# A change to a kernel

A Trainium2 kernel in raw Bass. Each change is traced through the code before it is run; then its result is given, and at the end why.

## The inputs

From the reference program:

~~~python
kernel_name = 'mk_gnn_ffn_d2_gnn_r32_04d515'
~~~

The reference program's inputs, by name, type and shape:

~~~text
x: float32 [256, 512]
src: int32 [8192]
dst: int32 [8192]
edge_type_2: int32 [8192]
edge_weight: float32 [8192]
L0_gnn_emb_1: float32 [512, 128]
L0_gnn_emb_2: float32 [512, 128]
L0_gnn_alpha_p: float32 [1]
L0_gnn_beta_p: float32 [1]
L0_ffn_router_w: float32 [16, 512]
L0_ffn_gate_w: float32 [16, 512, 1024]
L0_ffn_up_w: float32 [16, 512, 1024]
L0_ffn_down_w: float32 [16, 1024, 512]
L1_gnn_basis1: float32 [30, 512, 512]
L1_gnn_att1: float32 [2, 30]
L1_gnn_gate_w1: float32 [2, 512, 1]
L1_gnn_root1: float32 [512, 512]
L1_gnn_bias1: float32 [512]
L1_gnn_basis2: float32 [30, 512, 512]
L1_gnn_att2: float32 [2, 30]
L1_gnn_gate_w2: float32 [2, 512, 1]
L1_gnn_root2: float32 [512, 512]
L1_gnn_bias2: float32 [512]
L1_ffn_Wr: float32 [512, 8]
L1_ffn_W1: float32 [8, 512, 64]
L1_ffn_b1: float32 [8, 64]
L1_ffn_W2: float32 [8, 64, 512]
L1_ffn_b2: float32 [8, 512]
~~~

## The kernel

This version passes the check below. Parts that the changes do not touch are left out, as marked.

~~~python
from contextlib import ExitStack
import concourse.bass as bass
from concourse import mybir
F32 = mybir.dt.float32
BF16 = mybir.dt.bfloat16
I32 = mybir.dt.int32
ALU = mybir.AluOpType
ACT = mybir.ActivationFunctionType
AX = mybir.AxisListType
P = 128
N = 256
NT = N // P
H = 512
HC = H // P
E_EDGES = 8192
ECH = E_EDGES // P
ITERS = 5
NE, FF = 16, 1024
CAP = 64
NB = 30
BK = [P, P, P, (NB - 24) * 16]
BG = len(BK)
WC = H // 64
EARLY = 2
LATE_END = WC - 2
EPAIRS = 3
EPC = 12
EFIRST = ECH - 2 * EPC * (EPAIRS - 1)
E2, F2, C2 = 8, 64, 128
EPS = 1e-5
CPE = ECH // NE
PACK = 2 * (2 * CPE * P)
ROUND = 1.5 * 2**23
CONST = {}
_at = 0
for _name, _n in (("iota", N), ("ident", P), ("before", P), ("ones", P), ("diag16", 16), ("block16", 8),
                  ("regroup", P),
                  ("earlier_expert", NE * NE), ("slots", 2 * CAP), ("tie_order", NT * N)):
    CONST[_name] = (_at, _at + _n)
    _at += _n
NCONST = _at
LIMIT = CAP
def wait(eng, sem, value):
    if not (isinstance(value, int) and value <= 0):
        eng.wait_ge(sem, value)
class Chain:
    def __init__(self, eng, sem, base=0):
        self.eng, self.sem, self.base, self.n = eng, sem, base, 0
    def link(self, ins):
        self.n += 1
        ins.then_inc(self.sem, 1)
        self.eng.wait_ge(self.sem, self.base + self.n)
def build(nc, x_d, src_d, dst_d, type_d, ew_d, emb1_d, emb2_d, alpha_d, beta_d, rw_d, gate_d, up_d, down_d,
          basis1_d, att1_d, gw1_d, root1_d, bias1_d, basis2_d, att2_d, gw2_d, root2_d, bias2_d,
          wr_d, w1_d, b1_d, w2_d, b2_d, const_d, out_d):
    with ExitStack() as ctx:
        def sb(name, shape, dt=F32):
            return ctx.enter_context(nc.sbuf_tensor(name, shape, dt))
        def sem(name):
            return ctx.enter_context(nc.semaphore(name))
        bank = [ctx.enter_context(nc.psum_tensor(f"bank{i}", [P, 512], F32)) for i in range(8)]
        ring = sb("ring", [P, 6, 4096])
        wcomb = sb("wcomb", [P, 2 * WC, H])
        const = sb("const", [P, NCONST])
        def cst(name):
            a, b = CONST[name]
            return const[:, a:b]
        ident = cst("ident")
        iota_b = sb("iota_b", [P, N], BF16)
        zero_b = sb("zero_b", [P, 512], BF16)
        x = sb("x", [P, NT, H])
        h = sb("h", [P, NT, H])
        hT = sb("hT", [P, HC, N])
        CT = sb("CT", [P, 2, NT, N])
        attw = [sb(f"attw{l}", [P, BG, 2, 16]) for l in range(2)]
        atts = sb("atts", [P, 2, BG, 2])
        wstage = sb("wstage", [P, 2, H])
        root = sb("root", [P, HC, H])
        attb = [sb(f"attb{l}", [P, 2, NB]) for l in range(2)]
        rwT = sb("rwT", [P, HC, NE])
        bias = [sb(f"bias{l}", [P, H]) for l in range(2)]
        stat = sb("stat", [P, NT, 6])
        mv = sb("mv", [P, NT, 2])
        rstd = sb("rstd", [P, NT])
        area = sb("area", [P, 4096 + 2048])
        small = sb("small", [P, 1024])
        NOH = 8
        onehot = area[:, 0:NOH * 5 * N // 2].bitcast(BF16).rearrange("p (q k n) -> p q k n", q=NOH, k=5)
        later = wcomb[:, WC + EARLY:, :].rearrange("p a n -> p (a n)")
        emb = later[:, 0:1024].rearrange("p (k c d) -> p k c d", k=2, c=HC)
        sim_e = later[:, 1024:1536].rearrange("p (t s) -> p t s", t=NT)
        lrelu = later[:, 1536:2048].rearrange("p (t s) -> p t s", t=NT)
        x12T = later[:, 2048:2560]
        gate_w = later[:, 0:2048].rearrange("p (l r n) -> p l r n", l=2, r=2)
        count_1, count_0 = later[:, 2048:2560], later[:, 2560:3072]
        V = area[:, 0:512].rearrange("p (t s) -> p t s", t=NT)
        VT = area[:, 512:1024].rearrange("p (t s) -> p t s", t=NT)
        inb = area[:, 1024:2048].rearrange("p (t n) -> p t n", t=NT)
        out5 = area[:, 3072:5120].rearrange("p (q t n) -> p q t n", q=2, t=NT)
        xg = [area[:, 512 * q:512 * q + 256].rearrange("p (c s) -> p c s", c=HC) for q in range(2)]
        ST = [area[:, 512 * q + 256:512 * q + 512] for q in range(2)]
        S = [area[:, 1024 + 128 * q:1152 + 128 * q].rearrange("p (t s) -> p t s", t=NT) for q in range(2)]
        SW = [area[:, 1280 + 256 * q:1536 + 256 * q].rearrange("p (t s) -> p t s", t=NT) for q in range(2)]
        sg = area[:, 1792:2304]
        hid = [area[:, 2304 + 512 * q:2816 + 512 * q] for q in range(2)]
        hidT = [area[:, 3328 + 512 * q:3840 + 512 * q] for q in range(2)]
        y = [area[:, 4352 + 512 * q:4864 + 512 * q] for q in range(2)]
        count_onehot = area[:, 5376:5888].bitcast(BF16).rearrange("p (q k n) -> p q k n", q=2, k=2)
        gx = area[:, 0:2048].rearrange("p (r t n) -> p r t n", r=2, t=NT)
        gate_products = area[:, 4096:6144].rearrange("p (t r n) -> p t r n", t=NT, r=2)
        YT = area[:, 2048:4096].rearrange("p (c n) -> p c n", c=WC)
        act1 = area[:, 0:1024].rearrange("p (t n) -> p t n", t=NT)
        act1T = area[:, 1024:2048].rearrange("p (c n) -> p c n", c=HC)
        cmp = area[:, 2048:4096].bitcast(BF16).rearrange("p (t e s) -> p t e s", t=NT, e=E2)
        rw_sb = area[0:NE, 5632:6144]
        idx_i = sb("idx_i", [P, 3, ECH], I32)
        ew = sb("ew", [P, ECH])
        edge = sb("edge", [P, 7, ECH])
        wpart = sb("wpart", [P, 3, ECH], BF16)
        wr = sb("wr", [P, HC, E2])
        b1 = sb("b1", [P, E2 * F2])
        b2 = sb("b2", [E2, H])
        def sm(a, n=1):
            return small[:, a:a + n]
        alpha, beta = sm(0), sm(1)
        rmax, nmax, rsum, rinv, norm = (sm(2 + 2 * i, 2) for i in range(5))
        den, rden, ra, rb = (sm(12 + 2 * i, 2) for i in range(4))
        ab = sm(20)
        RL = sm(32, 32).rearrange("p (t e) -> p t e", t=NT)
        cmpg = sm(64, 512).rearrange("p (t a b) -> p t a b", t=NT, a=NE)
        rank = sm(576, 32).rearrange("p (t e) -> p t e", t=NT)
        mask = sm(608, 32).rearrange("p (t e) -> p t e", t=NT)
        rexp = sm(640, 32).rearrange("p (t e) -> p t e", t=NT)
        ce = sm(672, 32).rearrange("p (t e) -> p t e", t=NT)
        posm = sm(704, 32).rearrange("p (t e) -> p t e", t=NT)
        m1, s1, r1 = (sm(736 + 2 * i, 2) for i in range(3))
        gates = sm(744, 4)
        gate_logits = sm(752, 4)
        over = sm(848, 32).rearrange("p (t e) -> p t e", t=NT)
        attp = sm(64, 128).rearrange("p (l r b) -> p l r b", l=2, r=2)
        ce_over = sm(880, 32).rearrange("p (t e) -> p t e", t=NT)
        over_n = sm(912)
        spare = sm(1020)
        flag = sb("flag", [1, 1], I32)
        pmx, pnm, psum_, pinv = (small[0:E2, 748 + i:749 + i] for i in range(4))
        prow = sb("prow", [E2, N])
        PT = sb("PT", [E2, N])
        prob = sm(768, 16).rearrange("p (t e) -> p t e", t=NT)
        rank2 = sm(784, 16).rearrange("p (t e) -> p t e", t=NT)
        sel = sm(832, 16).rearrange("p (t e) -> p t e", t=NT)
        SLOT = [(4, 5, 0), (1, 2, 3)]
        LATE = [(4, 5), (4, 5), (0, 1), (4, 5)]
        late_bank = [bank[4], bank[4], bank[4], bank[3]]
        pair_basis = ring[:, 0:4, :].rearrange("p a n -> p (a n)")
        PAIR_BASES = ((0, 12), (12, 16), (16, 22), (22, NB))
        def w1v():
            return ring[:, 2, 0:2048].rearrange("p (c n) -> p c n", c=HC)
        def w2v():
            return ring[:, 2, 2048:4096].rearrange("p (c n) -> p c n", c=HC)
        ld_const, ld_x, ld_edges, ld_emb, ld_ab, ld_rw, ld_att, ld_bias, ld_root, ld_ffn = (
            sem(n) for n in ("ld_const", "ld_x", "ld_edges", "ld_emb", "ld_ab", "ld_rw", "ld_att", "ld_bias",
                             "ld_root", "ld_ffn"))
        basis_loaded = [sem(f"basis_loaded{q}") for q in range(2)]
        gate_loaded = [sem(f"gate_loaded{q}") for q in range(2)]
        up_loaded = [sem(f"up_loaded{q}") for q in range(2)]
        down_loaded = [sem(f"down_loaded{q}") for q in range(2)]
        ld_iota, ld_gates = sem("ld_iota"), [sem(f"ld_gates{l}") for l in range(2)]
        dve_chain = sem("dve_chain")
        zeros_set = sem("zeros_set")
        normed = sem("normed")
        var_ready, std_ready = sem("var_ready"), sem("std_ready")
        transposed = sem("transposed")
        hT_copied = sem("hT_copied")
        x12_done, x12_copied, logits_done, scaled_done, nmax_ready, exp_done = (
            sem(n) for n in ("x12_done", "x12_copied", "logits_done", "scaled_done", "nmax_ready", "exp_done"))
        rwT_done, rwT_copied = sem("rwT_done"), sem("rwT_copied")
        attw_ready = sem("attw_ready")
        onehot_ready, onehot_scaled, onehot_used = sem("onehot_ready"), sem("onehot_scaled"), sem("onehot_used")
        combined = [sem(f"combined{q}") for q in range(2)]
        wstaged = [sem(f"wstaged{q}") for q in range(2)]
        regrouped = [sem(f"regrouped{q}") for q in range(2)]
        wcopied = [sem(f"wcopied{q}") for q in range(2)]
        late_loaded = [sem(f"late_loaded{n}") for n in range(LATE_END - EARLY)]
        pair_loaded = [sem(f"pair_loaded{g}") for g in range(BG)]
        pair_added = sem("pair_added")
        late_combined, late_staged, late_regrouped, late_copied = (
            sem(n) for n in ("late_combined", "late_staged", "late_regrouped", "late_copied"))
        root_used = sem("root_used")
        ab_ready = sem("ab_ready")
        V_ready, VT_done, VT_copied = sem("V_ready"), sem("VT_done"), sem("VT_copied")
        count_ready, count_used, unpacked, counted = (
            sem(n) for n in ("count_ready", "count_used", "unpacked", "counted"))
        step_done, step_added = sem("step_done"), sem("step_added")
        router_done, rmax_ready, rexp_done, mask_ready, pos_done = (
            sem(n) for n in ("router_done", "rmax_ready", "rexp_done", "mask_ready", "pos_done"))
        S_ready, gathered, gather_copied = (sem(n) for n in ("S_ready", "gathered", "gather_copied"))
        gate_done, up_done, silu_done, hid_ready, hidT_done, hidT_copied, down_done, y_copied, scattered = (
            sem(n) for n in ("gate_done", "up_done", "silu_done", "hid_ready", "hidT_done", "hidT_copied",
                             "down_done", "y_copied", "scattered"))
        tile_0_scattered = sem("tile_0_scattered")
        glog_done, gate_sig, gx_ready, YT_done, YT_copied, rgcn_done = (
            sem(n) for n in ("glog_done", "gate_sig", "gx_ready", "YT_done", "YT_copied", "rgcn_done"))
        plog_done, pnm_ready, pexp_done, prow_ready, pt_done, prob_copied, pb_done, sel_ready, selT_done, \
            selT_copied, f1_done, f1_biased, gelu_done, act1_ready, a1T_done, a1T_copied, f2_done, x_final = (
                sem(n) for n in ("plog_done", "pnm_ready", "pexp_done", "prow_ready", "pt_done", "prob_copied",
                                 "pb_done", "sel_ready", "selT_done", "selT_copied", "f1_done",
                                 "f1_biased", "gelu_done", "act1_ready", "a1T_done", "a1T_copied", "f2_done",
                                 "x_final"))
        over_counted, over_summed, over_flag = sem("over_counted"), sem("over_summed"), sem("over_flag")
        rest_loaded, rest_gate_up, rest_silu, rest_hid, rest_hidT, rest_hidT_copied, rest_down, rest_added = (
            sem(n) for n in ("rest_loaded", "rest_gate_up", "rest_silu", "rest_hid", "rest_hidT", "rest_hidT_copied",
                             "rest_down", "rest_added"))
        stored = sem("stored")
        block = ctx.enter_context(nc.Block())
        def step_bank(k, t):
            return bank[((6, 7), (5, 0))[k % 2][t]][:]
        BASIS_DMAS = BG
        @block.sync
        def _(sp):
            def basis_chunk(basis_d, c, slots, loaded):
                for g in range(BG):
                    rows = basis_d[8 * g:8 * g + BK[g] // 16, bass.ds(c * 64, 64), :]
                    sp.dma_start(ring[0:BK[g], slots[g // 2], g % 2 * 4 * H:(g % 2 + 1) * 4 * H],
                                 rows.rearrange("b (i j) o -> b i (j o)", j=4)).then_inc(loaded, 16)
            for k, e_d in enumerate((src_d, dst_d, type_d)):
                sp.dma_start(idx_i[:, k], e_d.rearrange("(p c) -> p c", p=P)).then_inc(ld_edges, 16)
            sp.dma_start(ew[:], ew_d.rearrange("(p c) -> p c", p=P)).then_inc(ld_edges, 16)
            late_const = CONST["tie_order"][0]
            sp.dma_start(const[:, N:late_const], const_d[:, N:late_const]).then_inc(ld_const, 16)
            sp.dma_start(x[:], x_d.rearrange("(t p) n -> p t n", p=P)).then_inc(ld_x, 16)
            for k, e_d in enumerate((emb1_d, emb2_d)):
                sp.dma_start(emb[:, k], e_d.rearrange("(c p) d -> p c d", p=P)).then_inc(ld_emb, 16)
            for q in range(2):
                basis_chunk(basis1_d, q, (2 * q, 2 * q + 1), basis_loaded[q])
            with sp.Fori(1, WC // 2) as i:
                for q in range(2):
                    sp.wait_ge(combined[q], i)
                    basis_chunk(basis1_d, 2 * i + q, (2 * q, 2 * q + 1), basis_loaded[q])
            def expert_gate(e, q):
                sp.dma_start(ring[:, SLOT[q][0], :].rearrange("p (c f) -> p c f", c=HC),
                             gate_d[bass.ds(e, 1)].rearrange("e (c p) f -> p (e c) f", p=P)).then_inc(gate_loaded[q], 16)
            def expert_up(e, q):
                sp.dma_start(ring[:, SLOT[q][1], :].rearrange("p (c f) -> p c f", c=HC),
                             up_d[bass.ds(e, 1)].rearrange("e (c p) f -> p (e c) f", p=P)).then_inc(up_loaded[q], 16)
            def expert_down(e, q):
                sp.dma_start(ring[:, SLOT[q][2], :].rearrange("p (c n) -> p c n", c=FF // P),
                             down_d[bass.ds(e, 1)].rearrange("e (c p) n -> p (e c) n", p=P)).then_inc(down_loaded[q], 16)
# ... lines 248 to 311 left out
        def _(pool):
            pool.memset(zero_b[:], 0.0).then_inc(zeros_set, 1)
            pool.memset(CT[:], 0.0).then_inc(zeros_set, 1)
        @block.scalar
        def _(act):
# ... lines 317 to 322 left out
            def ln_sqrt(n, tiles=range(NT)):
                for t in tiles:
                    act.wait_ge(var_ready, NT * (n - 1) + t + 1)
                    act.activation(rstd[:, t:t + 1], rstd[:, t:t + 1], ACT.Sqrt).then_inc(std_ready, 1)
            def copy_hT(n, tiles=range(NT)):
                for t in tiles:
                    act.wait_ge(transposed, NT * (n - 1) + t + 1)
                    act.copy(hT[:, :, t * P:(t + 1) * P],
                             bank[5 + t][:].rearrange("p (c n) -> p c n", c=HC)).then_inc(hT_copied, 1)
            def scale_onehots(ch, k):
                act.wait_ge(onehot_ready, ch + 1)
                for m in (1, 2):
                    ins = act.mul(onehot[:, k, 2 + m], onehot[:, k, 1], edge[:, 4 + m, bass.ds(ch, 1)])
                ins.then_inc(onehot_scaled, 1)
            def stage(q, n):
                act.wait_ge(combined[q], n + 1)
                act.copy(wstage[:, q], bank[3 + q][:]).then_inc(wstaged[q], 1)
            def keep(q, n):
                act.wait_ge(regrouped[q], n + 1)
                act.copy(wcomb[:, bass.ds(n * 2 + q, 1), :].rearrange("p a n -> p (a n)"),
                         bank[3 + q][:]).then_inc(wcopied[q], 1)
            def weights_and_edges(i):
                for q in range(2):
                    for k in range(EPC):
                        scale_onehots(EFIRST + (2 * i - 2 + q) * EPC + k, (q * EPC + k) % NOH)
                    stage(q, i)
                    keep(1 - q, i - 1 + q)
# ... lines 350 to 382 left out
            def copy_gathered(e, q):
                act.wait_ge(gathered, e + 1)
                act.copy(area[:, 512 * q:512 * q + 512], bank[5][:]).then_inc(gather_copied, 1)
            def expert(e, q, last=False):
                act.wait_ge(gate_done, e + 1)
                wait(act, hid_ready, e)
                act.activation(sg, bank[2][:], ACT.Silu).then_inc(silu_done, 1)
                if not last:
                    copy_gathered(e + 1, 1 - q)
                act.wait_ge(hidT_done, e + 1)
                act.copy(hidT[q], bank[2][:]).then_inc(hidT_copied, 1)
                act.wait_ge(down_done, e + 1)
                act.copy(y[q], bank[4][:]).then_inc(y_copied, 1)
# ... lines 396 to 401 left out
            expert(NE - 2, 0)
            expert(NE - 1, 1, last=True)
            act.wait_ge(zeros_set, 1)
            act.activation(spare, zero_b[:, 0:1], ACT.Sqrt)
            act.wait_ge(scattered, NE)
            act.wait_ge(over_flag, 1)
# ... lines 408 to 412 left out
            def late_stage(n):
                act.wait_ge(late_combined, n + 1)
                act.copy(wstage[:, 0], late_bank[n][:]).then_inc(late_staged, 1)
            def late_keep(n):
                act.wait_ge(late_regrouped, n + 1)
                act.copy(wcomb[:, WC + EARLY + n], late_bank[n][:]).then_inc(late_copied, 1)
# ... lines 419 to 445 left out
            def copy_act1T(t):
                act.wait_ge(selT_done, t + 1)
                act.copy(PT[:, t * P:(t + 1) * P], bank[(7, 2)[t]][0:E2, 0:P]).then_inc(selT_copied, 1)
                act.wait_ge(a1T_done, t + 1)
                act.copy(act1T[:, :, t * P:(t + 1) * P],
                         bank[5 + t][:].rearrange("p (c n) -> p c n", c=HC)).then_inc(a1T_copied, 1)
# ... lines 452 to 456 left out
        def _(dve):
            chain = Chain(dve, dve_chain)
            link = chain.link
            def layer_norm(n, finish_x=None, tiles=range(NT)):
                for t in tiles:
                    if finish_x:
                        finish_x(t)
                    link(dve.bn_stats(stat[:, t], x[:, t]))
                    link(dve.bn_aggr(mv[:, t], stat[:, t]))
                    dve.tensor_scalar(rstd[:, t:t + 1], mv[:, t, 1:2], EPS, None, ALU.add).then_inc(var_ready, 1)
                    dve.wait_ge(std_ready, NT * (n - 1) + t + 1)
                    link(dve.reciprocal(rstd[:, t:t + 1], rstd[:, t:t + 1]))
                    dve.tensor_scalar(h[:, t], x[:, t], mv[:, t, 0:1], rstd[:, t:t + 1], ALU.subtract,
                                      ALU.mult).then_inc(normed, 1)
            def copy_hT(n, tiles=range(NT)):
                for t in tiles:
                    dve.wait_ge(transposed, NT * (n - 1) + t + 1)
                    dve.tensor_copy(hT[:, :, t * P:(t + 1) * P],
                                    bank[5 + t][:].rearrange("p (c n) -> p c n", c=HC)).then_inc(hT_copied, 1)
# ... lines 476 to 487 left out
            def edge_onehots(first, chunks, fresh=False):
                for k in chunks:
                    ch = first + k
                    col = [edge[:, m, bass.ds(ch, 1)] for m in range(5)]
                    b = k % NOH
                    if not fresh:
                        dve.wait_ge(onehot_used, ch - (NOH - 1))
                    dve.tensor_scalar(onehot[:, b, 1], iota_b[:], col[1], None, ALU.is_equal)
                    dve.tensor_scalar(onehot[:, b, 0], iota_b[:], col[0], None, ALU.is_equal)
                    dve.tensor_scalar(onehot[:, b, 2], iota_b[:], col[1], col[4], ALU.is_equal,
                                      ALU.mult).then_inc(onehot_ready, 1)
            edge_onehots(0, range(4), fresh=True)
            dve.wait_ge(ld_x, 16)
            layer_norm(1)
            copy_hT(1)
            edge_onehots(0, range(4, 8), fresh=True)
            dve.wait_ge(ld_const, 16)
            dve.wait_ge(ld_att, 32)
# ... lines 506 to 527 left out
            A = bank[0][:].rearrange("p (t s) -> p t s", t=NT)
# ... lines 529 to 554 left out
            link(dve.tensor_reduce(m1, RL, AX.X, ALU.max))
            dve.tensor_scalar(m1, m1, -1.0, None, ALU.mult).then_inc(rmax_ready, 1)
            eq = lrelu.rearrange("p t (a b) -> p t a b", a=NE)
            for t in range(NT):
                other = RL[:, t].unsqueeze(1).broadcast_to([P, NE, NE])
                own = RL[:, t].unsqueeze(2).broadcast_to([P, NE, NE])
                link(dve.tensor_tensor(cmpg[:, t], other, own, ALU.is_gt))
                link(dve.tensor_tensor(eq[:, t], other, own, ALU.is_equal))
                link(dve.tensor_tensor(eq[:, t], eq[:, t],
                                       cst("earlier_expert").rearrange("p (a b) -> p a b", a=NE), ALU.mult))
            link(dve.tensor_tensor(cmpg, cmpg, eq, ALU.add))
            link(dve.tensor_reduce(rank, cmpg, AX.X, ALU.add))
            dve.tensor_scalar(mask, rank, 1.5, None, ALU.is_lt).then_inc(mask_ready, 1)
            dve.wait_ge(mask_ready, 1)
            dve.wait_ge(rexp_done, NT)
            link(dve.tensor_tensor(rexp, rexp, mask, ALU.mult))
            link(dve.tensor_reduce(s1, rexp, AX.X, ALU.add))
            link(dve.reciprocal(r1, s1))
            for t in range(NT):
                link(dve.tensor_scalar(ce[:, t], rexp[:, t], r1[:, t:t + 1], None, ALU.mult))
            dve.wait_ge(pos_done, 1)
            pos = bank[7][:, 64:64 + NT * NE].rearrange("p (t e) -> p t e", t=NT)
            link(dve.scalar_tensor_tensor(posm, pos, 1.0, mask, ALU.add, ALU.mult))
            link(dve.tensor_scalar(posm, posm, -1.0, None, ALU.add))
            link(dve.tensor_scalar(over, posm, LIMIT - 0.5, None, ALU.is_ge))
            link(dve.tensor_tensor(ce_over, ce, over, ALU.mult))
            dve.tensor_reduce(over_n, over, AX.XY, ALU.add).then_inc(over_counted, 1)
            dve.wait_ge(over_summed, 1)
            dve.tensor_copy(flag[:], bank[7][0:1, 128:129]).then_inc(over_flag, 1)
            slots = cst("slots")
            def select(e, q):
                for t in range(NT):
                    dve.tensor_scalar(S[q][:, t], slots[:, 0:CAP], posm[:, t, bass.ds(e, 1)], None,
                                      ALU.is_equal).then_inc(S_ready, 1)
                    dve.tensor_scalar(SW[q][:, t], slots, posm[:, t, bass.ds(e, 1)], ce[:, t, bass.ds(e, 1)],
                                      ALU.is_equal, ALU.mult).then_inc(S_ready, 1)
            def count_onehots(ch, k):
                col = [edge[:, m, bass.ds(ch, 1)] for m in range(3)]
                wait(dve, count_used, ch - 1)
                dve.tensor_scalar(count_onehot[:, k, 0], iota_b[:], col[1], None, ALU.is_equal)
                dve.tensor_scalar(count_onehot[:, k, 1], iota_b[:], col[0], col[2], ALU.is_equal,
                                  ALU.mult).then_inc(count_ready, 1)
            def add_counts(e):
                dve.wait_ge(count_used, e * CPE)
                dve.tensor_scalar(count_1, bank[7][:], 1.0 / PACK, ROUND, ALU.mult, ALU.add).then_inc(unpacked, 1)
                dve.wait_ge(unpacked, e * 2 - 3)
                dve.tensor_scalar(count_1, count_1, -ROUND, None, ALU.add).then_inc(unpacked, 1)
                dve.wait_ge(unpacked, e * 2 - 2)
                dve.scalar_tensor_tensor(count_0, count_1, -float(PACK), bank[7][:], ALU.mult,
                                         ALU.add).then_inc(unpacked, 2)
                dve.wait_ge(unpacked, e * 2)
                for r, c in enumerate((count_0, count_1)):
                    total = CT[:, r].rearrange("p t s -> p (t s)")
                    dve.tensor_tensor(total, total, c, ALU.add).then_inc(counted, 1)
                dve.wait_ge(counted, e)
            def expert(e, q, first=False, last=False):
                if q == 0 and not first:
                    add_counts(e)
                for k in range(2):
                    count_onehots(e * CPE + k, k)
                if not last:
                    select(e + 1, 1 - q)
                dve.wait_ge(silu_done, e + 1)
                dve.wait_ge(up_done, e + 1)
                dve.tensor_tensor(hid[q], sg, bank[3][:], ALU.mult).then_inc(hid_ready, 1)
                for k in range(2, CPE):
                    count_onehots(e * CPE + k, k % 2)
            dve.wait_ge(zeros_set, 2)
            select(0, 0)
            expert(0, 0, first=True)
            expert(1, 1)
            with dve.Fori(1, NE // 2 - 1) as i:
                for q in range(2):
                    expert(2 * i + q, q)
            expert(NE - 2, 0)
            expert(NE - 1, 1, last=True)
            with dve.If(dve.value_load(flag[:], min_val=0, max_val=NT * P * NE) > 0):
                dve.tensor_copy(small[:, 1022:1023], over_n).then_inc(rest_added, 1)
                with dve.Fori(0, NE) as e:
                    for t in range(NT):
                        for f in range(2):
                            k = 2 * t + f
                            dve.wait_ge(rest_silu, e * 2 * NT + k + 1)
                            dve.tensor_tensor(hid[0], sg, bank[3][:], ALU.mult).then_inc(rest_hid, 1)
                            dve.wait_ge(rest_hidT, e * 2 * NT + k + 1)
                            dve.tensor_copy(hidT[0], bank[2][:]).then_inc(rest_hidT_copied, 1)
                        dve.wait_ge(rest_down, e * NT + t + 1)
                        dve.scalar_tensor_tensor(x[:, t], bank[4][:], ce_over[:, t, bass.ds(e, 1)], x[:, t],
                                                 ALU.mult, ALU.add).then_inc(rest_added, 1)
                dve.wait_ge(rest_added, NE * NT + 1)
            for t in range(NT):
                if t == 0:
                    dve.wait_ge(tile_0_scattered, 1)
                else:
                    dve.wait_ge(scattered, NE)
                layer_norm(3, lambda t: link(dve.tensor_tensor(x[:, t], x[:, t], bank[t][:], ALU.add)), tiles=(t,))
            pair_sum = [wcomb[:, 2 * WC - 2 + r] for r in range(2)]
            def gate_dots(l, t):
                dve.wait_ge(ld_gates[l], 16)
                wait(dve, glog_done, NT * l)
                dve.wait_ge(normed, NT * (2 + l) + t + 1)
                for r in range(2):
                    ins = dve.scalar_tensor_tensor(gate_products[:, t, r], h[:, t], 1.0, gate_w[:, l, r], ALU.mult, ALU.mult,
                                                   accum_out=gate_logits[:, 2 * t + r:2 * t + r + 1])
                ins.then_inc(glog_done, 1)
            for t in range(NT):
                gate_dots(0, t)
            def combine_pair(first, end):
                def add(b):
                    basis = pair_basis[:, bass.ds(b * H, H)]
                    for r in range(2):
                        a = attb[1][:, r, bass.ds(b, 1)]
                        if isinstance(b, int) and b == 0:
                            dve.tensor_scalar(pair_sum[r], basis, a, None, ALU.mult).then_inc(pair_added, 1)
                        else:
                            dve.wait_ge(pair_added, b * 2 + r - 1)
                            dve.scalar_tensor_tensor(pair_sum[r], basis, a, pair_sum[r], ALU.mult,
                                                     ALU.add).then_inc(pair_added, 1)
                for g in range(first // 8, (end + 7) // 8):
                    lo, hi = max(first, 8 * g), min(end, 8 * g + 8)
                    dve.wait_ge(pair_loaded[g], 16)
                    if lo == 0:
                        add(0)
                        lo = 1
                    with dve.Fori(lo, hi) as b:
                        add(b)
            for l in range(2):
                dve.wait_ge(gate_sig, l + 1)
                for t in range(NT):
                    dve.tensor_scalar(gx[:, 0, t], h[:, t], gates[:, 2 * t:2 * t + 1], None,
                                      ALU.mult).then_inc(gx_ready, 1)
                if l == 0:
                    add_counts(NE)
                    for t in range(NT):
                        combine_pair(*PAIR_BASES[t])
                        dve.wait_ge(rgcn_done, t + 1)
                        dve.wait_ge(gx_ready, 4)
                        dve.wait_ge(ld_bias, 16 * 2)
                        link(dve.tensor_tensor(h[:, t], bank[5 + t][:], bias[0][:], ALU.add))
                        dve.tensor_scalar(h[:, t], h[:, t], 0.0, None, ALU.max).then_inc(normed, 1)
                        gate_dots(1, t)
                    combine_pair(*PAIR_BASES[2])
            combine_pair(*PAIR_BASES[3])
            for t in range(NT):
                link(dve.tensor_tensor(x[:, t], x[:, t], bias[1][:], ALU.add))
            def second_layer(t):
                dve.wait_ge(rgcn_done, NT + t + 1)
                link(dve.tensor_tensor(x[:, t], x[:, t], bank[5 + t][:], ALU.add))
            for t in range(NT):
                layer_norm(4, second_layer, tiles=(t,))
            dve.wait_ge(ld_ffn, 16 * (5 + HC))
            def bias_f1(t):
                dve.wait_ge(f1_done, t + 1)
                dve.tensor_tensor(act1[:, t], bank[5 + t][:], b1[:], ALU.add).then_inc(f1_biased, 1)
            bias_f1(0)
            dve.wait_ge(plog_done, 1)
            link(dve.tensor_reduce(pmx, bank[7][0:E2, 0:N], AX.X, ALU.max))
            dve.tensor_scalar(pnm, pmx, -1.0, None, ALU.mult).then_inc(pnm_ready, 1)
            dve.wait_ge(pexp_done, 1)
            link(dve.reciprocal(pinv, psum_))
            dve.tensor_scalar(prow[:], prow[:], pinv, None, ALU.mult).then_inc(prow_ready, 1)
            dve.wait_ge(pt_done, 1)
            dve.tensor_copy(prob, bank[7][:, 256:256 + NT * E2].rearrange("p (t e) -> p t e", t=NT)).then_inc(prob_copied, 1)
            order = cst("tie_order").rearrange("p (t s) -> p t s", t=NT)
            for t in range(NT):
                for e in range(E2):
                    dve.wait_ge(pb_done, e // 2 + 1)
                    ins = dve.scalar_tensor_tensor(cmp[:, t, e], order[:, t], prob[:, t, e:e + 1],
                                                   bank[e // 2][:, (e % 2) * N:(e % 2) * N + N], ALU.mult, ALU.is_lt,
                                                   accum_out=rank2[:, t, e:e + 1])
                link(ins)
                link(dve.tensor_scalar(rank2[:, t], rank2[:, t], C2 - 0.5, None, ALU.is_lt))
                dve.tensor_tensor(sel[:, t], rank2[:, t], prob[:, t], ALU.mult).then_inc(sel_ready, 1)
                dve.wait_ge(sel_ready, t + 1)
                dve.wait_ge(gelu_done, t + 1)
                a = act1[:, t].rearrange("p (e f) -> p e f", e=E2)
                dve.tensor_tensor(a, a, sel[:, t].unsqueeze(2).broadcast_to([P, E2, F2]),
                                  ALU.mult).then_inc(act1_ready, 1)
                if t == 0:
                    bias_f1(1)
            for t in range(NT):
                dve.wait_ge(f2_done, t + 1)
                dve.tensor_tensor(x[:, t], x[:, t], bank[4 - t][:], ALU.add).then_inc(x_final, 1)
        @block.tensor
        def _(pe):
            def mm(out, lhsT, rhs, start, stop):
                return pe.matmul(out, lhsT, rhs, start=start, stop=stop, skip_group_check=True)
            def transpose_h(n, tiles=range(NT)):
                for t in tiles:
                    pe.wait_ge(normed, NT * (n - 1) + t + 1)
                    for c in range(HC):
                        ins = pe.transpose(bank[5 + t][:, c * P:(c + 1) * P], h[:, t, c * P:(c + 1) * P], ident)
                    ins.then_inc(transposed, 1)
            def keep_clock_up(n):
                for _ in range(n):
                    mm(bank[4][:], zero_b[:, 0:P], zero_b[:], True, True)
            def edges(ch, k):
                pe.wait_ge(onehot_ready, ch + 1)
                pe.wait_ge(onehot_scaled, ch + 1)
                for t in range(NT):
                    lhsT = onehot[:, k, 0, t * P:(t + 1) * P]
                    for m in range(3):
                        ins = mm(bank[0][:, t * N:(t + 1) * N], lhsT, onehot[:, k, 2 + m], False, False)
                ins.then_inc(onehot_used, 1)
            def combine(l, slots, acc):
                for g in range(BG):
                    for j in range(4):
                        ins = mm(acc[32 * j:32 * j + 32, :], attw[l][0:BK[g], g].rearrange("p r i -> p (r i)"),
                                 ring[0:BK[g], slots[g // 2], (g % 2 * 4 + j) * H:(g % 2 * 4 + j + 1) * H],
                                 g == 0, g == BG - 1)
                return ins
            def combine_early(l, q, n):
                pe.wait_ge(basis_loaded[q], (n + 1) * 16 * BASIS_DMAS)
                wait(pe, wcopied[q], n)
                combine(l, (2 * q, 2 * q + 1), bank[3 + q]).then_inc(combined[q], 1)
            def regroup(q, n):
                pe.wait_ge(wstaged[q], n + 1)
                mm(bank[3 + q][:], cst("regroup"), wstage[:, q], True, True).then_inc(regrouped[q], 1)
            def weights_and_edges(i):
                for q in range(2):
                    for k in range(EPC):
                        if k == EPC - NOH:
                            combine_early(0, q, i)
                            regroup(1 - q, i - 1 + q)
                        edges(EFIRST + (2 * i - 2 + q) * EPC + k, (q * EPC + k) % NOH)
            pe.wait_ge(zeros_set, 1)
            mm(bank[0][:], zero_b[:, 0:P], zero_b[:], True, False)
            for k in range(4):
                edges(k, k)
            pe.wait_ge(ld_const, 16)
            transpose_h(1)
            pe.wait_ge(hT_copied, NT)
            pe.wait_ge(ld_emb, 32)
            for k in range(2):
                for c in range(HC):
                    ins = mm(bank[7][:, k * N:(k + 1) * N], emb[:, k, c], hT[:, c], c == 0, c == HC - 1)
            ins.then_inc(x12_done, 1)
            pe.wait_ge(ld_rw, 16)
            for c in range(HC):
                ins = pe.transpose(bank[6][:, c * NE:(c + 1) * NE], rw_sb[:, c * P:(c + 1) * P], ident[0:NE, 0:NE])
            ins.then_inc(rwT_done, 1)
            for k in range(4, 8):
                edges(k, k)
            pe.wait_ge(x12_copied, 1)
            for t in range(NT):
                ins = mm(bank[5][:, t * N:(t + 1) * N], x12T[:, t * P:(t + 1) * P], x12T[:, N:2 * N], True, True)
            ins.then_inc(logits_done, 1)
            pe.wait_ge(attw_ready, 2)
            combine_early(0, 0, 0)
            for k in range(8, EFIRST):
                if k == EFIRST - 4:
                    combine_early(0, 1, 0)
                    regroup(0, 0)
                edges(k, k % NOH)
            with pe.Fori(1, EPAIRS) as i:
                weights_and_edges(i)
            combine_early(0, 0, EPAIRS)
            regroup(1, EPAIRS - 1)
            pe.wait_ge(V_ready, NT)
            for s in range(NT):
                for t in range(NT):
                    ins = pe.transpose(bank[5][:, s * N + t * P:s * N + (t + 1) * P], V[:, t, s * P:(s + 1) * P], ident)
            ins.then_inc(VT_done, 1)
            regroup(0, EPAIRS)
            pe.wait_ge(VT_copied, 1)
            for k in range(ITERS):
                if k == 2:
                    combine_early(0, 1, EPAIRS)
                for s in range(NT):
                    wait(pe, step_added, NT * (k - 1) + s + 1)
                    for t in range(NT):
                        cur = h[:, s] if k == 0 else out5[:, (k - 1) % 2, s]
                        ins = mm(step_bank(k, t), VT[:, s, t * P:(t + 1) * P], cur, s == 0, s == NT - 1)
                        if s == NT - 1:
                            ins.then_inc(step_done, 1)
            regroup(1, WC // 2 - 1)
            combine_early(1, 0, WC // 2)
            transpose_h(2)
            pe.wait_ge(hT_copied, 2 * NT)
            pe.wait_ge(rwT_copied, 1)
            for t in range(NT):
                for c in range(HC):
                    ins = mm(bank[7][:, t * NE:(t + 1) * NE], hT[:, c, t * P:(t + 1) * P], rwT[:, c, 0:NE], c == 0, c == HC - 1)
            ins.then_inc(router_done, 1)
            regroup(0, WC // 2)
            combine_early(1, 1, WC // 2)
            pe.wait_ge(mask_ready, 1)
            mm(bank[7][:, 64:64 + NE], cst("before"), mask[:, 0], True, True)
            mm(bank[7][:, 64 + NE:64 + 2 * NE], cst("before"), mask[:, 1], True, False)
            mm(bank[7][:, 64 + NE:64 + 2 * NE], cst("ones"), mask[:, 0], False, True).then_inc(pos_done, 1)
            pe.wait_ge(over_counted, 1)
            mm(bank[7][0:1, 128:129], over_n, cst("ones")[:, 0:1], True, True).then_inc(over_summed, 1)
            pe.wait_ge(over_flag, 1)
            for b in (0, 1):
                mm(bank[b][:], zero_b[:, 0:P], zero_b[:], True, False)
            def gather(e, q):
                pe.wait_ge(S_ready, 4 * (e + 1))
                wait(pe, gather_copied, e)
                for c in range(HC):
                    for s in range(NT):
                        ins = mm(bank[5][:, c * CAP:(c + 1) * CAP], h[:, s, c * P:(c + 1) * P], S[q][:, s],
                                 s == 0, s == NT - 1)
                for t in range(NT):
                    ins = pe.transpose(bank[5][:, N + t * P:N + (t + 1) * P], SW[q][:, t], ident)
                ins.then_inc(gathered, 1)
            def count_edges(e, first, end):
                for k in range(first, end):
                    pe.wait_ge(count_ready, e * CPE + k + 1)
                    for t in range(NT):
                        ins = mm(bank[7][:, t * N:(t + 1) * N], count_onehot[:, k % 2, 0, t * P:(t + 1) * P],
                                 count_onehot[:, k % 2, 1], False, False)
                    ins.then_inc(count_used, 1)
            def scatter_tile(t, e, q):
                pe.wait_ge(y_copied, e + 1)
                return mm(bank[t][:], ST[q][:, t * P:(t + 1) * P], y[q], False, False)
            def scatter(e, q, last=False):
                for t in range(NT):
                    ins = scatter_tile(t, e, q)
                    if last and t == 0:
                        ins.then_inc(tile_0_scattered, 1)
                ins.then_inc(scattered, 1)
            def expert(e, q, first=False, last=False):
                g, u, d = SLOT[q]
                pe.wait_ge(gate_loaded[q], 16 * (e // 2 + 1) if isinstance(e, int) else (e - q) * 8 + 16)
                pe.wait_ge(gather_copied, e + 1)
                for c in range(HC):
                    for f in range(2):
                        ins = mm(bank[2][64 * f:64 * f + 64, :], xg[q][:, c], ring[:, g, c * FF + f * 512:c * FF + f * 512 + 512],
                                 c == 0, c == HC - 1)
                ins.then_inc(gate_done, 1)
                pe.wait_ge(up_loaded[q], 16 * (e // 2 + 1) if isinstance(e, int) else (e - q) * 8 + 16)
                wait(pe, hid_ready, e)
                for c in range(HC):
                    for f in range(2):
                        ins = mm(bank[3][64 * f:64 * f + 64, :], xg[q][:, c], ring[:, u, c * FF + f * 512:c * FF + f * 512 + 512],
                                 c == 0, c == HC - 1)
                ins.then_inc(up_done, 1)
                if last:
                    scatter_tile(0, e - 1, 1 - q)
                elif not first:
                    scatter(e - 1, 1 - q)
                if not last:
                    gather(e + 1, 1 - q)
                pe.wait_ge(hid_ready, e + 1)
                for c in range(HC):
                    ins = pe.transpose(bank[2][:, c * P:(c + 1) * P], hid[q][:, c * P:(c + 1) * P], ident)
                ins.then_inc(hidT_done, 1)
                if q == 0:
                    wait(pe, counted, e)
                    mm(bank[7][:], zero_b[:, 0:P], zero_b[:], True, False)
                count_edges(e, 0, 2)
                pe.wait_ge(down_loaded[q], 16 * (e // 2 + 1) if isinstance(e, int) else (e - q) * 8 + 16)
                pe.wait_ge(hidT_copied, e + 1)
                wait(pe, y_copied, e)
                for c in range(HC):
                    for f in range(2):
                        ins = mm(bank[4][64 * f:64 * f + 64, :], hidT[q][:, c * P + 64 * f:c * P + 64 * f + 64],
                                 ring[:, d, (f * HC + c) * H:(f * HC + c + 1) * H], c == 0, c == HC - 1)
                ins.then_inc(down_done, 1)
                count_edges(e, 2, CPE)
                if last:
                    scatter_tile(1, e - 1, 1 - q).then_inc(scattered, 1)
            regroup(1, WC // 2)
            gather(0, 0)
            for q in range(2):
                pe.wait_ge(wcopied[q], (WC + EARLY) // 2)
            expert(0, 0, first=True)
            expert(1, 1)
            with pe.Fori(1, NE // 2 - 1) as i:
                for q in range(2):
                    expert(2 * i + q, q)
            expert(NE - 2, 0)
            expert(NE - 1, 1, last=True)
            scatter(NE - 1, 1, last=True)
            pe.wait_ge(y_copied, NE)
            with pe.If(pe.value_load(flag[:], min_val=0, max_val=NT * P * NE) > 0):
                with pe.Fori(0, NE) as e:
                    pe.wait_ge(rest_loaded, e * 48 + 48)
                    for t in range(NT):
                        for f in range(2):
                            k = 2 * t + f
                            for w, b in ((0, 2), (1, 3)):
                                for c in range(HC):
                                    ins = mm(bank[b][:], hT[:, c, t * P:(t + 1) * P],
                                             ring[:, w, c * FF + f * 512:c * FF + f * 512 + 512], c == 0, c == HC - 1)
                            ins.then_inc(rest_gate_up, 1)
                            pe.wait_ge(rest_hid, e * 2 * NT + k + 1)
                            for c in range(HC):
                                ins = pe.transpose(bank[2][:, c * P:(c + 1) * P], hid[0][:, c * P:(c + 1) * P], ident)
                            ins.then_inc(rest_hidT, 1)
                            pe.wait_ge(rest_hidT_copied, e * 2 * NT + k + 1)
# ... lines 946 to 951 left out
            def combine_late(n):
                pe.wait_ge(late_loaded[n], 16 * BASIS_DMAS)
                wait(pe, late_copied, n - (n == 3))
                combine(1, LATE[n], late_bank[n]).then_inc(late_combined, 1)
            def regroup_late(n):
                pe.wait_ge(late_staged, n + 1)
                mm(late_bank[n][:], cst("regroup"), wstage[:, 0], True, True).then_inc(late_regrouped, 1)
            for l in range(2):
                if l == 0:
# ... lines 961 to 988 left out
                def add(t, chunks, last=False):
                    for c in chunks:
                        ins = mm(bank[5 + t][:], YT[:, c, t * P:(t + 1) * P], wcomb[:, l * WC + c], False,
                                 last and c == chunks[-1])
                    return ins
                if l == 0:
                    pe.wait_ge(YT_copied, 3)
                    add(0, range(WC - 2))
                    pe.wait_ge(YT_copied, 4)
                    add(0, range(WC - 2, WC), last=True).then_inc(rgcn_done, 1)
                    add(1, range(WC), last=True).then_inc(rgcn_done, 1)
                    transpose_h(4, range(1))
                    combine_late(1)
                    transpose_h(4, range(1, 2))
                    regroup_late(1)
                else:
# ... lines 1005 to 1015 left out
                    pe.wait_ge(late_copied, 4)
                    add(0, (5,), last=True).then_inc(rgcn_done, 1)
                    add(1, range(1, 5))
                    transpose_h(5, range(1))
                    add(1, range(5, WC), last=True).then_inc(rgcn_done, 1)
            def first_product(t, chunks):
                for c in chunks:
                    ins = mm(bank[5 + t][:], hT[:, c, t * P:(t + 1) * P], w1v()[:, c], c == 0, c == HC - 1)
                if c == HC - 1:
                    ins.then_inc(f1_done, 1)
# ... lines 1026 to 1047 left out
            for t in range(NT):
# ... lines 1049 to 1054 left out
                pe.wait_ge(selT_copied, t + 1)
                mm(bank[4 - t][:], PT[:, t * P:(t + 1) * P], b2[:], True, False)
                pe.wait_ge(a1T_copied, t + 1)
                for c in range(HC):
                    ins = mm(bank[4 - t][:], act1T[:, c, t * P:(t + 1) * P], w2v()[:, c], False, c == HC - 1)
                ins.then_inc(f2_done, 1)
_INS = ["x", "src", "dst", "edge_type_2", "edge_weight", "L0_gnn_emb_1", "L0_gnn_emb_2", "L0_gnn_alpha_p",
# ... lines 1062 to 1065 left out
def constants():
    import numpy as np
    c = np.zeros((P, NCONST), np.float32)
    def put(name, value):
        a, b = CONST[name]
        c[:, a:b] = value
# ... lines 1072 to 1084 left out
    put("iota", np.arange(N))
    s = np.arange(2 * CAP) % CAP
    put("slots", np.where(s < LIMIT, s, -5))
    return c
def kernel(**inputs):
# ... lines 1090 to 1095 left out
    for name in _INS + ["shape_constants"]:
        a = constants() if name == "shape_constants" else _np.ascontiguousarray(inputs[name])
        arrays[f"in_{name}_dram"] = a
        args.append(nc.dram_tensor(f"in_{name}_dram", a.shape, _mybir.dt.from_np(a.dtype), kind="ExternalInput").ap())
    args.append(nc.dram_tensor("out_0_dram", (N, H), F32, kind="ExternalOutput").ap())
# ... lines 1101 to 1104 left out
~~~

## The check

Each version is built for the chip and then run in the instruction-level simulator with its race detector on. The run must end, and the outputs must be finite and agree with the reference within bounds. A version can fail by a data race, a semaphore race, a deadlock, NaN or inf, wrong values, a read of memory that it has not written, or a refusal by the build. The simulator fills memory that was never written with NaN and refuses most reads of bytes that still belong to an earlier tile.

## Change 1, to the kernel above

~~~diff
--- before.py
+++ after.py
@@ -39,7 +39,7 @@
     CONST[_name] = (_at, _at + _n)
     _at += _n
 NCONST = _at
-LIMIT = CAP
+LIMIT = 30
 def wait(eng, sem, value):
     if not (isinstance(value, int) and value <= 0):
         eng.wait_ge(sem, value)
~~~

### Trace

1. The diff has one hunk: `LIMIT = CAP` (64) becomes `LIMIT = 30`. Two printed lines use it. In `constants()`, `np.where(s < LIMIT, s, -5)` fills `slots`, 128 columns. On the vector queue, `over` is `posm >= LIMIT - 0.5`, which feeds `ce_over`, `over_n`, `flag` and the `If` blocks. No shape, bank or semaphore is renamed.

2. Slot values. Columns 0..29 and 64..93 hold 0..29; the others hold -5. `posm = (pos + 1) * mask - 1`, so an unselected token holds -1 and a selected one its exclusive count. Could -5 match? The minimum of `posm` is -1, so it cannot. Position 29 lies below 29.5 and has a slot; position 30 lies above and has none. Every assignment is therefore either gathered or marked over, never both.

3. Empty slots. S columns 30..63 are zero, written in full by `tensor_scalar`, so `xg` is finite zero there and silu(0)*0 = 0. The SW rows are zero as well. No unwritten memory enters.

4. Is the overflow path now taken? 256 tokens times two choices (`rank < 1.5`) give 512 assignments over 16 experts, an average of 32. Sixteen experts with 30 slots hold only 480, so at least 32 assignments are over on any input. `flag` is at least 32 and at most 512, within `max_val` = 4096. Previously the path ran only beyond 64, so the verdict rests on it.

5. `flag`: DVE writes it and incs `over_flag`. PE waits for `over_flag` before clearing banks 0 and 1; DVE later waits for `up_done` from PE, so its own `value_load` follows the write. ACT also waits `over_flag`, 1.

6. First trip, e=0, t=0, f=0. PE waits `rest_loaded` 48, fills banks 2 and 3 from `hT`, and incs `rest_gate_up`. Do old users remain? Bank 2: PE waited `hidT_copied` 16. Bank 3 and `sg`: PE waited `hid_ready` 16. Bank 4: PE waits `y_copied`, NE. `hT` holds layer norm 2; DVE rewrites `h` only after its `If`, so that text survives for the rest path.

7. DVE waits `rest_silu` 1, writes `hid[0]`, incs `rest_hid`. PE waits 1 and transposes into bank 2, whose ACT read came before `rest_silu`. DVE waits `rest_hidT` 1, copies to `hidT[0]`, incs `rest_hidT_copied`; PE waits 1. The next k refills banks 2 and 3 after that wait, so both are free. The earlier PE reads of `hidT[0]` precede `rest_hidT`, since matmuls complete in program order by the Trainium skill's TensorE page.

8. Counts. Middle trip e=7, t=1, f=0: k=2, waits at 31. Last, e=15, k=3: 64, equal to 16*4 increments. `rest_down` goes to e*2+t+1, ending at 32. `rest_added` starts with one increment from the small copy and reaches 33, matching the wait `NE * NT + 1`. None can exceed its supply.

9. `x[:, t]` is read and written again by DVE one expert later. The intervening `rest_down` wait depends on PE, which consumes `hid` and `hidT` made by later DVE instructions; the PE wait on `rest_added` and the down products are left out. So are the ring loads on SP and the ACT body. These lines are not guessed at.

10. Values. Scatter adds the slotted part to banks 0 and 1; the rest path adds FFN(h)*`ce_over` to `x`. `ce_over = ce * over` keeps exactly the unslotted weights. Layer norm 3 adds bank t to `x`, after the final `rest_added` wait. The total matches the former result apart from summation order.

11. Is bank 4 rewritten while DVE reads its last rest product? `keep_clock_up` writes bank 4, but no call is printed after the loop. `combine_late` also uses it; what orders it is partly in left-out lines. This remains the open point.

12. Weighing. Slots and `over` partition the work exactly, the semaphore totals meet, and the printed handshakes order banks 2, 3, `sg`, `hid[0]` and `hidT[0]`. The riskiest new access is the DVE read of bank 4 into `x`; `dve.wait_ge(rest_down, e * NT + t + 1)` orders it after its product, while its protection from the next write lies partly in left-out lines. A pass is forecast, with a bank race as the residual risk.

Verdict before the run: it passes the check (chance of passing: 79 in 100).

### Result

The version failed with a data race.

~~~text
PsumBankConflict: PSUM bank conflict (core 0): DVE READ(bank4) and the earlier PE WRITE(bank4) both use PSUM bank 4, partitions 0-31, and nothing orders them: the earlier instruction is PE instruction #2435 and engine DVE is only synchronized with PE instructions through #2423.
Prior Instruction I-3446 :  PE Matmult out=[dt.float32@bank4_set:[[512, 128], [1, 512]]] in=[dt.bfloat16@zero_b_set:[[512, 128], [1, 512]], dt.bfloat16@zero_b_set:[[512, 128], [1, 128]]] start_tensor_calc=True stop_tensor_calc=True tile_size=(128, 128) tile_position=(0, 0) 
Current Instruction I-1871 : DVE TensorScalarPtr out=[dt.float32@x_set+512:[[1024, 128], [1, 512]]] in=[dt.float32@bank4_set:[[512, 128], [1, 512]], dt.float32@small_set:R[DVE_tmp_1876][[1024, 128], [1, 1]], dt.float32@x_set+512:[[1024, 128], [1, 512]]] op0=AluOpType.mult reverse0=False op1=AluOpType.add reverse1=False apply_transpose=False is_tensor_scalar_addr=False is_scalar_tensor_tensor=True is_tensor_tensor_scan=False negate_second_output=False  update:S[rest_added]++1
~~~

## Trying a fix

Step 11 left this open. I-3446, PE #2435, has `keep_clock_up`'s zero operands and both flags True; I-1871 is the `x[:, 1]` read of bank 4, synchronized only through #2423. PE needs a DVE signal after that read, valid on both branches; `combine_late` needs it too.

~~~diff
--- before.py
+++ after.py
@@ -212,4 +212,5 @@
                              "rest_down", "rest_added"))
         stored = sem("stored")
+        rest_read = sem("rest_read")
         block = ctx.enter_context(nc.Block())
         def step_bank(k, t):
@@ -643,4 +644,5 @@
                                                  ALU.mult, ALU.add).then_inc(rest_added, 1)
                 dve.wait_ge(rest_added, NE * NT + 1)
+            dve.tensor_copy(small[:, 1022:1023], over_n).then_inc(rest_read, 1)
             for t in range(NT):
                 if t == 0:
@@ -747,4 +749,5 @@
                     ins.then_inc(transposed, 1)
             def keep_clock_up(n):
+                pe.wait_ge(rest_read, 1)
                 for _ in range(n):
                     mm(bank[4][:], zero_b[:, 0:P], zero_b[:], True, True)
@@ -950,4 +953,5 @@
                                          f == 0 and c == 0, f == 1 and c == HC - 1)
                         ins.then_inc(rest_down, 1)
+            pe.wait_ge(rest_read, 1)
             def combine_late(n):
                 pe.wait_ge(late_loaded[n], 16 * BASIS_DMAS)
~~~

The copy issues after `rest_added` reaches 33, hence after the last bank 4 read; without overflow it issues directly. Both PE waits need 1 and get 1. No `keep_clock_up` call is printed: one inside the rest loop would deadlock, but that is unlikely. Column 1022 is rewritten only after its first write is counted. The left-out SP and ACT lines could still hold a second fault on this path. Chance of passing: 80 in 100.

The patched version passed the check.

The run confirms that a PE wait for `rest_read` after DVE's last read cures the race; the patched version was not run on a chip. It keeps `LIMIT = 30`, but gives up PE running ahead of DVE after the `If`, even without overflow. The wait before `combine_late` was not tested alone, so "`combine_late` needs it too" is unproven: it and the placing of the `keep_clock_up` call guess at left-out lines. The wait inside `keep_clock_up` was not tested alone either. A call before or inside the rest loop would have deadlocked, so with this run every call comes after the wait before `combine_late`, and that wait covers the helper too.

## Why change 1 failed

The rule, from the message and the Trainium skill's PSUM page, is that two engines using one bank and quadrant must be ordered. `rest_down` orders the read after its product; it does not hold back the next write. With the limit at 64 the run presumably skipped this block, so the DVE read never ran; the passing kernel's branch value is not printed.

On a chip an overlap raises `PSUM_COLLISION` and can spoil the read or zero the product first, so harm is possible whenever timing lets them meet.

The trace in hindsight. Step 11 held the fault and left it as an open point. It asked about bank 4, then wrote "`keep_clock_up` writes bank 4, but no call is printed after the loop", and turned to `combine_late`. A helper defined on the PE queue is most likely called somewhere, and no printed line calls it, so any call lies in left-out lines, several of which follow the rest loop. The printed definition has no wait and overwrites bank 4, while DVE's last read signals only `rest_added`, on which no printed PE line waits. That was enough to rank a race above the residual risk that step 12 gave it.

Step 6 is short of a link rather than wrong: `copy_hT` rewrites `hT` only after `transposed`, and `transpose_h` raises that only after `normed`, so the rewrite of `hT` does follow DVE's rewrite of `h`. Step 9 spoke of a left-out PE wait on `rest_added` without a printed line for it. One may order the writes inside the loop, but the message shows that none held this zero matmul back until the read was done. Step 12 named the bank 4 read as riskiest, yet forecast a pass with the next write still unaccounted for. Steps 4 and 8 recount correctly: at least 32 over, `rest_down` 32, `rest_added` 33.

To carry over. When a change makes a dormant branch run, check each PSUM bank and quadrant that the branch reads or writes against the accesses to it by other engines, filler matmuls included, and look for what orders each pair: here, a wait that holds the next write until the read is done.
